# A change to a kernel

A Trainium2 kernel in Tile for eight cores. Each change is traced through the code before it is run; then its result is given, and at the end why.

## The inputs

From the reference program:

~~~python
kernel_name = 'mk_flamingo_gated_d1_seqx_r4_378b94'
~~~

The reference program's inputs, by name, type and shape, before any split over the cores:

~~~text
x: bfloat16 [16, 256, 256]
ctx_1024: bfloat16 [16, 256, 256]
g_xattn: bfloat16 [1]
g_ffn: bfloat16 [1]
L0_xattn_gamma_media: bfloat16 [256]
L0_xattn_beta_media: bfloat16 [256]
L0_xattn_gamma_lat: bfloat16 [256]
L0_xattn_beta_lat: bfloat16 [256]
L0_xattn_Wq: bfloat16 [256, 1024]
L0_xattn_bq: bfloat16 [1024]
L0_xattn_Wkv: bfloat16 [256, 2048]
L0_xattn_bkv: bfloat16 [2048]
L0_xattn_Wo: bfloat16 [1024, 256]
L0_xattn_bo: bfloat16 [256]
L0_ffn_Wg: bfloat16 [256, 8]
L0_ffn_bg: bfloat16 [8]
L0_ffn_W1: bfloat16 [8, 256, 1024]
L0_ffn_b1: bfloat16 [8, 1024]
L0_ffn_W2: bfloat16 [8, 1024, 256]
L0_ffn_b2: bfloat16 [8, 256]
~~~

## The kernel

This version passes the check below. Lines that stand in the diff are not repeated here, as marked.

~~~python
import numpy as np
from concourse import bass, mybir
AF = mybir.ActivationFunctionType
OP = mybir.AluOpType
# ... lines 5 to 10 stand in the diff
    s = (("core_a", "core_b", "hbm"), None, None)
    return {"x": s, "ctx_1024": s}
# ... lines 13 to 282 stand in the diff
~~~

## The check

Each version is built for the chip and then run in the instruction-level simulator with its race detector on. The run must end, and the outputs must be finite and agree with the reference within bounds. A version can fail by a data race, a semaphore race, a deadlock, NaN or inf, wrong values, a read of memory that it has not written, or a refusal by the build. The simulator fills memory that was never written with NaN and refuses most reads of bytes that still belong to an earlier tile. Tile gives a tile its slot at its first write; tiles of one tag take their slots in the order in which the code first writes them, while other ready work may be reordered; a deadlock over slots is found when the kernel is built. The race detector takes semaphore waits and drains, with what follows from them, as order. Queue order serves between TensorE's matmuls and transposes, except in the row-tile case below; on another engine it does not order a compute instruction's write after an earlier compute instruction's read, whatever the distance. It also counts as data races, when nothing orders them, two engines on one PSUM bank and 32-partition quadrant, reads included; two matmuls from different row tiles of one tiling mode into one bank and quadrant; and two Pool instructions in which different Q7 cores both read or both write the same 16 partitions, the cores being counted from each operand's start partition. A wait on an engine's compute instruction covers its earlier compute instructions. Most reads of SBUF or PSUM bytes last written under another tensor's name are refused, padding included.

## Change 1, to the kernel above

~~~diff
--- before.py
+++ after.py
@@ -5,6 +5,9 @@
 AX = mybir.AxisListType
 BF = mybir.dt.bfloat16
 F32 = mybir.dt.float32
+F16 = mybir.dt.float16
+I32 = mybir.dt.int32
+EN = mybir.EngineType
 EPS = 1e-5
 H, DH, D, INNER, E, F = 8, 128, 256, 1024, 8, 1024
 def input_shard_spec():
@@ -13,270 +16,520 @@
 def kernel(tc, ins, outs):
     nc = tc.nc
     ins = {k: v[(slice(None),) * len(v.shape)] for k, v in ins.items()}
-    x, ctx = ins["x"], ins["ctx_1024"]
-    Wq, Wkv, Wo = ins["L0_xattn_Wq"], ins["L0_xattn_Wkv"], ins["L0_xattn_Wo"]
-    W1, W2 = ins["L0_ffn_W1"], ins["L0_ffn_W2"]
     out = outs[0][:, :, :]
-    ident_np = np.eye(128, dtype=np.float32)
-    ident_d = nc.inline_tensor(ident_np, name="ident_c")
-    iota_d = nc.inline_tensor(np.tile(np.arange(8, dtype=np.float32), (128, 1)), name="iota8_c")
+    consts_np = np.concatenate([np.eye(128), np.triu(np.ones((128, 128)), 1),
+                                np.tile(np.arange(8), (128, 1))], axis=1).astype(np.float32)
+    consts_d = nc.inline_tensor(consts_np, name="consts_c")
+    iota1_d = nc.inline_tensor(np.tile(np.arange(1, 513, dtype=np.float16), (128, 1)), name="iota1_c")
     with (
         tc.sbuf_pool(name="const", bufs=1) as cp,
         tc.sbuf_pool(name="work", bufs=2) as wp,
+        tc.psum_pool(name="ps", bufs=2) as ps,
+        tc.manual_schedule(engines={EN.PE, EN.Activation, EN.DVE}),
     ):
-        def load_tokens(src, name):
-            t = cp.tile([128, 4, D], BF, name=name)
-            v = src.flatten_outer_dims().rearrange("(n p) d -> p n d", p=128)
-            nc.sync.dma_start(out=t[:], in_=v)
-            return t
-        xt = load_tokens(x, "xt")
-        ct = load_tokens(ctx, "ct")
-        ident = cp.tile([128, 128], F32, name="ident")
-        nc.scalar.dma_start(out=ident[:], in_=ident_d[:])
+        Kern(tc, nc, ins, out, cp, wp, ps, consts_d, iota1_d).run()
+class Kern:
+    def __init__(self, tc, nc, ins, out, cp, wp, ps, consts_d, iota1_d):
+        self.tc, self.nc, self.ins, self.out = tc, nc, ins, out
+        self.cp, self.wp, self.ps = cp, wp, ps
+        self.consts_d, self.iota1_d = consts_d, iota1_d
+    def big(self):
+        return self.ps.tile([128, 4, 256], F32, name="st", tag="st")
+    def od(self):
+        return self.ps.tile([128, 512], F32, name="od", tag="od")
+    def mm(self, shape, dt=F32):
+        return self.ps.tile(shape, dt, name="mm", tag="mm")
+    def load(self):
+        nc, cp, ins = self.nc, self.cp, self.ins
+        sp, act, pool = nc.sync, nc.scalar, nc.gpsimd
+        self.xt = [cp.tile([128, 2, D], BF, name=f"xt{b}") for b in range(2)]
+        self.ct = [cp.tile([128, 2, D], BF, name=f"ct{b}") for b in range(2)]
+        xv = ins["x"].rearrange("b (n p) d -> b p n d", p=128)
+        cv = ins["ctx_1024"].rearrange("b (n p) d -> b p n d", p=128)
+        sp.dma_start(out=self.xt[0][:], in_=xv[0])
+        act.dma_start(out=self.ct[0][:], in_=cv[0])
+        consts = cp.tile([128, 264], F32, name="consts")
+        sp.dma_start(out=consts[:], in_=self.consts_d[:])
+        self.ident, self.tri, self.iota8 = consts[:, 0:128], consts[:, 128:256], consts[:, 256:264]
         rows = cp.tile([128, 128], BF, name="rows")
         nc.vector.memset(rows[:], 0.0)
-        R = {}
+        self.R = {}
         r0 = 0
         for nm, n in (("L0_xattn_gamma_media", 2), ("L0_xattn_beta_media", 2), ("L0_xattn_gamma_lat", 2),
-                      ("L0_xattn_beta_lat", 2), ("L0_xattn_bq", 8), ("L0_xattn_bkv", 16), ("L0_ffn_b1", 64)):
+                      ("L0_xattn_beta_lat", 2), ("L0_xattn_bq", 8), ("L0_ffn_b1", 64), ("L0_ffn_b2", 16)):
             src = ins[nm]
             src = src.flatten() if len(src.shape) > 1 else src
-            nc.scalar.dma_start(out=rows[r0:r0 + n, :], in_=src.rearrange("(n p) -> n p", p=128))
-            R[nm] = r0
+            pool.dma_start(out=rows[r0:r0 + n, :], in_=src.rearrange("(n p) -> n p", p=128))
+            self.R[nm] = r0
             r0 += n
-        wq = cp.tile([128, 2, INNER], BF, name="wq")
-        nc.sync.dma_start(out=wq[:], in_=Wq.rearrange("(k p) n -> p k n", p=128))
-        wkv = cp.tile([128, 2, 2 * INNER], BF, name="wkv")
-        nc.sync.dma_start(out=wkv[:], in_=Wkv.rearrange("(k p) n -> p k n", p=128))
-        wo = cp.tile([128, 8, D], BF, name="wo")
-        nc.sync.dma_start(out=wo[:], in_=Wo.rearrange("(k p) n -> p k n", p=128))
-        bo = cp.tile([1, D], BF, name="bo")
-        nc.scalar.dma_start(out=bo[:], in_=ins["L0_xattn_bo"].rearrange("(o n) -> o n", o=1))
+        pool.dma_start(out=rows[r0:r0 + 8, :], in_=ins["L0_xattn_bkv"][INNER:2 * INNER].rearrange("(n p) -> n p", p=128))
+        self.R["bv"] = r0
+        self.rows = rows
+        self.wkv = cp.tile([128, 2, 2 * INNER], BF, name="wkv")
+        wkv = ins["L0_xattn_Wkv"].rearrange("(k p) n -> p k n", p=128)
+        self.wq = cp.tile([128, 2, INNER], BF, name="wq")
+        wq = ins["L0_xattn_Wq"].rearrange("(k p) n -> p k n", p=128)
+        sp.dma_start(out=self.wkv[:, :, 0:INNER], in_=wkv[:, :, 0:INNER])
+        act.dma_start(out=self.wq[:], in_=wq)
+        sp.dma_start(out=self.wkv[:, :, INNER:2 * INNER], in_=wkv[:, :, INNER:2 * INNER])
+        sp.dma_start(out=self.xt[1][:], in_=xv[1])
+        sp.dma_start(out=self.ct[1][:], in_=cv[1])
+        self.wo = cp.tile([128, 8, D], BF, name="wo")
+        sp.dma_start(out=self.wo[:], in_=ins["L0_xattn_Wo"].rearrange("(k p) n -> p k n", p=128))
         ga = cp.tile([128, 2], BF, name="ga")
-        nc.scalar.dma_start(out=ga[:, 0:1], in_=ins["g_xattn"].rearrange("(o n) -> o n", o=1).broadcast_to([128, 1]))
-        nc.scalar.dma_start(out=ga[:, 1:2], in_=ins["g_ffn"].rearrange("(o n) -> o n", o=1).broadcast_to([128, 1]))
+        for i, nm in enumerate(("g_xattn", "g_ffn")):
+            sp.dma_start(out=ga[:, i:i + 1], in_=ins[nm].rearrange("(o n) -> o n", o=1).broadcast_to([128, 1]))
+        self.bob = cp.tile([128, D], BF, name="bob")
+        sp.dma_start(out=self.bob[:], in_=ins["L0_xattn_bo"].rearrange("(o n) -> o n", o=1).broadcast_to([128, D]))
         bg = cp.tile([128, E], BF, name="bg")
-        nc.scalar.dma_start(out=bg[:], in_=ins["L0_ffn_bg"].rearrange("(o n) -> o n", o=1).broadcast_to([128, E]))
+        sp.dma_start(out=bg[:], in_=ins["L0_ffn_bg"].rearrange("(o n) -> o n", o=1).broadcast_to([128, E]))
         wg = cp.tile([128, 2, E], BF, name="wg")
-        nc.scalar.dma_start(out=wg[:], in_=ins["L0_ffn_Wg"].rearrange("(k p) n -> p k n", p=128))
-        b2 = cp.tile([E, D], BF, name="b2")
-        nc.scalar.dma_start(out=b2[:], in_=ins["L0_ffn_b2"])
-        iota8 = cp.tile([128, E], F32, name="iota8")
-        nc.scalar.dma_start(out=iota8[:], in_=iota_d[:])
-        w1, w2 = [], []
+        sp.dma_start(out=wg[:], in_=ins["L0_ffn_Wg"].rearrange("(k p) n -> p k n", p=128))
+        self.iota1 = cp.tile([128, 512], F16, name="iota1")
+        sp.dma_start(out=self.iota1[:], in_=self.iota1_d[:])
+        self.w1, self.w2 = [], []
         for e in range(E):
             a = cp.tile([128, 2, F], BF, name=f"w1_{e}")
-            nc.sync.dma_start(out=a[:], in_=W1[e].rearrange("(k p) n -> p k n", p=128))
-            w1.append(a)
-            b = cp.tile([128, 8, D], BF, name=f"w2_{e}")
-            nc.sync.dma_start(out=b[:], in_=W2[e].rearrange("(k p) n -> p k n", p=128))
-            w2.append(b)
-        identb = cp.tile([128, 128], BF, name="identb")
-        nc.vector.tensor_copy(identb[:], ident[:])
-        ones = cp.tile([1, 128], BF, name="ones")
-        nc.vector.memset(ones[:], 1.0)
-        tg = cp.tile([128, 2], F32, name="tg")
-        nc.scalar.activation(tg[:], ga[:], AF.Tanh)
-        wgf = cp.tile([128, 2, E], F32, name="wgf")
-        nc.gpsimd.tensor_copy(wgf[:], wg[:])
-        bgf = cp.tile([128, E], F32, name="bgf")
-        nc.gpsimd.tensor_copy(bgf[:], bg[:])
-        cols = cp.tile([128, 128], F32, name="cols")
-        x2 = cp.tile([128, 4, D], F32, name="x2")
-        scale = DH ** -0.5
-        def stats(src, mul, add, tag):
-            st = wp.tile([128, 6], F32, name="st", bufs=4)
-            nc.vector.bn_stats(st[:], src)
-            mv = wp.tile([128, 2], F32, name="mv", bufs=4)
-            nc.vector.bn_aggr(mv[:], st[:])
-            r = wp.tile([128, 1], F32, name="rs", bufs=4)
-            nc.vector.tensor_scalar(r[:], mv[:, 1:2], mul, add, OP.mult, OP.add)
-            nc.scalar.activation(r[:], r[:], AF.Ln)
-            nc.scalar.activation(r[:], r[:], AF.Exp, scale=-0.5)
-            return mv, r
-        with tc.sbuf_pool(name="att", bufs=1) as ap_, tc.sbuf_pool(name="awork", bufs=2) as awp:
-            kvT = ap_.tile([128, 2, 1024], BF, name="kvT")
-            qT = ap_.tile([128, H, 512], BF, name="qT")
-            kT = ap_.tile([128, H, 1024], BF, name="kT")
-            vv = ap_.tile([128, 8, INNER], BF, name="vv")
-            oT = ap_.tile([128, H, 512], BF, name="oT")
-            with tc.psum_pool(name="ps_a", bufs=2) as pp:
-                pc = pp.tile([128, 128], BF, name="pt", tag="pt")
-                nc.tensor.transpose(pc[:], rows[:], identb[:])
-                nc.vector.tensor_copy(cols[:], pc[:])
-                cs = cp.tile([128, 8], F32, name="cs")
-                nc.vector.tensor_scalar(cs[:], cols[:, R["L0_xattn_bq"]:R["L0_xattn_bq"] + 8], scale, None, OP.mult)
-                def col(nm, i):
-                    return cols[:, R[nm] + i:R[nm] + i + 1]
-                for b in range(2):
-                    for which, src in (("lat", xt), ("media", ct)):
-                        xh = wp.tile([128, 2, D], BF, name="xh", bufs=4)
-                        for i in range(2):
-                            n = 2 * b + i
-                            if which == "lat":
-                                mv, r = stats(src[:, n, :], 1.0 + EPS, EPS * EPS, "l")
-                            else:
-                                mv, r = stats(src[:, n, :], 1.0, EPS, "m")
-                            nc.vector.tensor_scalar(xh[:, i, :], src[:, n, :], mv[:, 0:1], r[:], OP.subtract, OP.mult)
-                        for k in range(2):
-                            pt = pp.tile([128, 256], BF, name="pt", tag="pt")
-                            for i in range(2):
-                                nc.tensor.transpose(pt[:, i * 128:(i + 1) * 128], xh[:, i, k * 128:(k + 1) * 128], identb[:])
-                            o = b * 512 + (256 if which == "lat" else 0)
-                            nc.vector.tensor_scalar(kvT[:, k, o:o + 256], pt[:], col(f"L0_xattn_gamma_{which}", k),
-                                                    col(f"L0_xattn_beta_{which}", k), OP.mult, OP.add)
-            with (
-                tc.psum_pool(name="ps_mm", bufs=2) as pmm,
-                tc.psum_pool(name="ps_sim", bufs=3) as psim,
-                tc.psum_pool(name="ps_pt", bufs=2) as ppt,
-                tc.psum_pool(name="ps_o", bufs=1) as po,
-            ):
-                lat2 = kvT[:].rearrange("p k (b t) -> p k b t", b=2)
-                flip = [0]
-                def evac(dst, src, bias):
-                    flip[0] ^= 1
-                    if bias is None:
-                        if flip[0]:
-                            nc.scalar.copy(dst, src)
-                        else:
-                            nc.vector.tensor_copy(dst, src)
+            sp.dma_start(out=a[:], in_=ins["L0_ffn_W1"][e].rearrange("(k p) n -> p k n", p=128))
+            self.w1.append(a)
+            w = cp.tile([128, 8, D], BF, name=f"w2_{e}")
+            sp.dma_start(out=w[:], in_=ins["L0_ffn_W2"][e].rearrange("(k p) n -> p k n", p=128))
+            self.w2.append(w)
+        self.identb = cp.tile([128, 128], BF, name="identb")
+        pool.tensor_copy(self.identb[:], self.ident)
+        self.trib = cp.tile([128, 128], BF, name="trib")
+        pool.tensor_copy(self.trib[:], self.tri)
+        self.onesb = cp.tile([128, 128], BF, name="onesb")
+        pool.memset(self.onesb[:], 1.0)
+        self.wgf = cp.tile([128, 2, E], F32, name="wgf")
+        pool.tensor_copy(self.wgf[:], wg[:])
+        self.bgf = cp.tile([128, E], F32, name="bgf")
+        pool.tensor_copy(self.bgf[:], bg[:])
+        nc.scalar.preload_act_table_set("natural_log_exp_and_others")
+        self.ga = ga
+        self.tg = cp.tile([128, 2], F32, name="tg")
+        self.cols = cp.tile([128, 128], F32, name="cols")
+        self.kvT = cp.tile([128, 2, 1024], BF, name="kvT")
+        self.vv = cp.tile([128, 8, INNER], BF, name="vv")
+        self.oT = cp.tile([128, H, 512], BF, name="oT")
+        self.xr = cp.tile([128, 4, D], F32, name="xr")
+        self.x2 = cp.tile([128, 4, D], F32, name="x2")
+        self.yT = [cp.tile([128, 2, 768], BF, name=f"yT{b}") for b in range(2)]
+        self.q, self.k, self.S_, self.PT_ = {}, {}, {}, {}
+    def col(self, nm, i, n=1):
+        return self.cols[:, self.R[nm] + i:self.R[nm] + i + n]
+    def make_cols(self):
+        nc = self.nc
+        pc = self.mm([128, 128], BF)
+        nc.tensor.transpose(pc[:], self.rows[:], self.identb[:])
+        nc.vector.tensor_copy(self.cols[:], pc[:])
+    def make_tg(self):
+        nc, tg = self.nc, self.tg
+        nc.scalar.activation(tg[:], self.ga[:], AF.Exp, scale=2.0)
+        nc.vector.tensor_scalar(tg[:], tg[:], 1.0, None, OP.add)
+        nc.vector.reciprocal(tg[:], tg[:])
+        nc.vector.tensor_scalar(tg[:], tg[:], -2.0, 1.0, OP.mult, OP.add)
+    def bo_fold(self):
+        nc = self.nc
+        bvb = self.cp.tile([128, 8, 128], BF, name="bvb")
+        nc.gpsimd.tensor_copy(bvb[:], self.cols[:, self.R["bv"]:self.R["bv"] + 8, None].broadcast_to([128, 8, 128]))
+        yield
+        p = self.mm([128, D])
+        for h in range(H):
+            nc.tensor.matmul(p[:], bvb[:, h, :], self.wo[:, h, :], start=h == 0, stop=h == 7)
+        t = self.cp.tile([128, D], F32, name="tbo")
+        nc.vector.tensor_tensor(t[:], p[:], self.bob[:], OP.add)
+        yield
+        for n in range(4):
+            nc.vector.scalar_tensor_tensor(self.xr[:, n, :], t[:], self.tg[:, 0:1], self.xt[n // 2][:, n % 2, :], OP.mult, OP.add)
+            if n % 2:
+                yield
+    def ln_steps(self, b):
+        nc, wp = self.nc, self.wp
+        srcs = [(self.xt[b], 0), (self.xt[b], 1), (self.ct[b], 0), (self.ct[b], 1)]
+        mv = wp.tile([128, 4, 2], F32, name="mv4")
+        for i, (t, n) in enumerate(srcs):
+            st = wp.tile([128, 6], F32, name="st6", bufs=4)
+            nc.vector.bn_stats(st[:], t[:, n, :])
+            nc.vector.bn_aggr(mv[:, i, :], st[:])
+            if i % 2:
+                yield
+        rs = wp.tile([128, 4], F32, name="rs4")
+        nc.vector.tensor_scalar(rs[:, 0:2], mv[:, 0:2, 1], 1.0 + EPS, EPS * EPS, OP.mult, OP.add)
+        nc.vector.tensor_scalar(rs[:, 2:4], mv[:, 2:4, 1], EPS, None, OP.add)
+        nc.scalar.activation(rs[:], rs[:], AF.Ln)
+        nc.scalar.activation(rs[:], rs[:], AF.Exp, scale=-0.5)
+        yield
+        xh = wp.tile([128, 4, D], BF, name="xh", bufs=1)
+        for i, (t, n) in enumerate(srcs):
+            nc.vector.tensor_scalar(xh[:, i, :], t[:, n, :], mv[:, i, 0:1], rs[:, i:i + 1], OP.subtract, OP.mult)
+            if i % 2:
+                yield
+        pt = self.mm([128, 2, 2, 256], BF)
+        for w, nm in enumerate(("lat", "media")):
+            for k in range(2):
+                for i in range(2):
+                    nc.tensor.transpose(pt[:, w, k, i * 128:(i + 1) * 128], xh[:, 2 * w + i, k * 128:(k + 1) * 128], self.identb[:])
+        for w, nm in enumerate(("lat", "media")):
+            for k in range(2):
+                o = b * 512 + (256 if nm == "lat" else 0)
+                nc.vector.tensor_scalar(self.kvT[:, k, o:o + 256], pt[:, w, k, :], self.col(f"L0_xattn_gamma_{nm}", k),
+                                        self.col(f"L0_xattn_beta_{nm}", k), OP.mult, OP.add)
+            yield
+    def proj_v(self, b, jt, c):
+        nc = self.nc
+        p = self.mm([128, 512])
+        o = b * 512 + jt * 128
+        for k in range(2):
+            nc.tensor.matmul(p[:], self.kvT[:, k, o:o + 128], self.wkv[:, k, INNER + c * 512:INNER + (c + 1) * 512],
+                             start=k == 0, stop=k == 1)
+        dst = self.vv[:, 4 * b + jt, c * 512:(c + 1) * 512]
+        if jt % 2:
+            nc.vector.tensor_copy(dst, p[:])
+        else:
+            nc.scalar.copy(dst, p[:])
+    def qk(self, u):
+        nc = self.nc
+        b, h = divmod(u, 8)
+        q = self.wp.tile([128, 256], BF, name="q", bufs=4)
+        k_ = self.wp.tile([128, 512], BF, name="k", bufs=4)
+        p = self.mm([128, 512])
+        for k in range(2):
+            nc.tensor.matmul(p[:], self.wkv[:, k, h * 128:(h + 1) * 128], self.kvT[:, k, b * 512:(b + 1) * 512],
+                             start=k == 0, stop=k == 1)
+        nc.scalar.copy(k_[:], p[:])
+        p = self.mm([128, 512])
+        for k in range(2):
+            nc.tensor.matmul(p[:, 0:256], self.wq[:, k, h * 128:(h + 1) * 128], self.kvT[:, k, b * 512 + 256:(b + 1) * 512],
+                             start=k == 0, stop=k == 1)
+        nc.vector.tensor_scalar(q[:], p[:, 0:256], self.col("L0_xattn_bq", h), None, OP.add)
+        self.q[u], self.k[u] = q, k_
+    def score(self, u):
+        nc = self.nc
+        q, k_ = self.q.pop(u), self.k.pop(u)
+        s = self.big()
+        for j in range(4):
+            nc.tensor.matmul(s[:, j, :], k_[:, j * 128:(j + 1) * 128], q[:], start=True, stop=True)
+        PT = self.wp.tile([128, 4, 256], BF, name="PT", bufs=3)
+        nc.scalar.activation(PT[:], s[:], AF.Exp, scale=DH ** -0.5)
+        self.PT_[u] = PT
+    def addup(self, u):
+        nc = self.nc
+        PT = self.PT_[u]
+        t1 = self.wp.tile([128, 2, 256], BF, name="t1", bufs=2)
+        nc.vector.tensor_tensor(t1[:], PT[:, 0:2, :], PT[:, 2:4, :], OP.add)
+        t2 = self.wp.tile([128, 256], BF, name="t2", bufs=2)
+        nc.vector.tensor_tensor(t2[:], t1[:, 0, :], t1[:, 1, :], OP.add)
+        self.S_[u] = t2
+    def av(self, u):
+        nc = self.nc
+        b, h = divmod(u, 8)
+        PT, t2 = self.PT_.pop(u), self.S_.pop(u)
+        o = self.od()
+        nc.tensor.matmul(o[:, 256:512], self.onesb[:], t2[:], start=True, stop=True)
+        for j in range(4):
+            nc.tensor.matmul(o[:, 0:256], self.vv[:, 4 * b + j, h * 128:(h + 1) * 128], PT[:, j, :], start=j == 0, stop=j == 3)
+        r = self.wp.tile([128, 256], F32, name="r", bufs=2)
+        nc.vector.reciprocal(r[:], o[:, 256:512])
+        nc.vector.tensor_tensor(self.oT[:, h, b * 256:(b + 1) * 256], o[:, 0:256], r[:], OP.mult)
+    def project_out(self, n):
+        nc = self.nc
+        p = self.mm([128, D])
+        for h in range(H):
+            nc.tensor.matmul(p[:], self.oT[:, h, n * 128:(n + 1) * 128], self.wo[:, h, :], start=h == 0, stop=h == 7)
+        nc.vector.scalar_tensor_tensor(self.x2[:, n, :], p[:], self.tg[:, 0:1], self.xr[:, n, :], OP.mult, OP.add)
+    def route(self, b):
+        nc, wp, cp = self.nc, self.wp, self.cp
+        x2 = self.x2
+        mv = wp.tile([128, 2, 2], F32, name="mv2")
+        for i in range(2):
+            st = wp.tile([128, 6], F32, name="st6", bufs=4)
+            nc.vector.bn_stats(st[:], x2[:, 2 * b + i, :])
+            nc.vector.bn_aggr(mv[:, i, :], st[:])
+        rs = wp.tile([128, 2], F32, name="rs2")
+        nc.vector.tensor_scalar(rs[:], mv[:, :, 1], EPS, None, OP.add)
+        nc.scalar.activation(rs[:], rs[:], AF.Ln)
+        nc.scalar.activation(rs[:], rs[:], AF.Exp, scale=-0.5)
+        yield
+        xn = wp.tile([128, 2, D], F32, name="xn", bufs=1)
+        xnb = wp.tile([128, 2, D], BF, name="xnb")
+        for i in range(2):
+            nc.vector.tensor_scalar(xn[:, i, :], x2[:, 2 * b + i, :], mv[:, i, 0:1], rs[:, i:i + 1], OP.subtract, OP.mult)
+        nc.gpsimd.tensor_copy(xnb[:], xn[:])
+        self.xnb = xnb
+        yield
+        t = self.mm([128, 2, 256])
+        for i in range(2):
+            for k in range(2):
+                nc.tensor.transpose(t[:, k, i * 128:(i + 1) * 128], xn[:, i, k * 128:(k + 1) * 128], self.ident)
+        xnT = wp.tile([128, 2, 256], F32, name="xnT")
+        nc.scalar.copy(xnT[:], t[:])
+        yield
+        g = self.mm([128, 2, E])
+        for i in range(2):
+            for k in range(2):
+                nc.tensor.matmul(g[:, i, :], xnT[:, k, i * 128:(i + 1) * 128], self.wgf[:, k, :], start=k == 0, stop=k == 1)
+        gs = wp.tile([128, 2, E], F32, name="gs")
+        nc.vector.tensor_tensor(gs[:], g[:], self.bgf[:, None, :].broadcast_to([128, 2, E]), OP.add)
+        nc.vector.tensor_scalar(gs[:], gs[:], 1.0 / (1.0 + 1e-6), None, OP.mult)
+        mx = wp.tile([128, 2, 8], F32, name="mx")
+        ix = wp.tile([128, 2, 8], mybir.dt.uint32, name="ix")
+        for i in range(2):
+            nc.vector.max(mx[:, i, :], gs[:, i, :])
+        for i in range(2):
+            nc.vector.max_index(ix[:, i, :], mx[:, i, :], gs[:, i, :])
+        yield
+        ixf = wp.tile([128, 2, 2], F32, name="ixf")
+        nc.vector.tensor_copy(ixf[:], ix[:, :, 0:2])
+        OH = wp.tile([128, 2, 2, E], F32, name="OH")
+        nc.vector.tensor_tensor(OH[:], self.iota8[:, None, None, :].broadcast_to([128, 2, 2, E]),
+                                ixf[:, :, :, None].broadcast_to([128, 2, 2, E]), OP.is_equal)
+        M = wp.tile([128, 2, E], BF, name="M")
+        nc.vector.tensor_tensor(M[:], OH[:, :, 0, :], OH[:, :, 1, :], OP.add)
+        dw = wp.tile([128, 2], F32, name="dw")
+        nc.vector.tensor_tensor(dw[:], mx[:, :, 0], mx[:, :, 1], OP.subtract)
+        w12 = wp.tile([128, 2, 2], F32, name="w12")
+        if b == 0:
+            nc.scalar.activation(dw[:], dw[:], AF.Exp, scale=-1.0)
+            nc.vector.tensor_scalar(w12[:, :, 1], dw[:], 1.0, None, OP.add)
+            nc.vector.reciprocal(w12[:, :, 0], w12[:, :, 1])
+        else:
+            nc.scalar.activation(dw[:], dw[:], AF.Tanh, scale=0.5)
+            nc.vector.tensor_scalar(w12[:, :, 0], dw[:], 0.5, 0.5, OP.mult, OP.add)
+        yield
+        C = self.mm([128, 3, E])
+        for i in range(2):
+            nc.tensor.matmul(C[:, 2, :], self.onesb[:], M[:, i, :], start=i == 0, stop=i == 1)
+        nc.tensor.matmul(C[:, 0, :], self.trib[:], M[:, 0, :], start=True, stop=True)
+        nc.tensor.matmul(C[:, 1, :], self.onesb[:], M[:, 0, :], start=True, stop=False)
+        nc.tensor.matmul(C[:, 1, :], self.trib[:], M[:, 1, :], start=False, stop=True)
+        ci = cp.tile([128, 16], I32, name=f"ci{b}")
+        nc.vector.tensor_scalar(ci[:, 0:8], C[:, 2, :], 1.0, None, OP.max)
+        N = wp.tile([128, E], F32, name="N")
+        nc.vector.tensor_copy(N[:], C[:, 2, :])
+        inc = wp.tile([128, E], F32, name="inc")
+        nc.vector.tensor_tensor_scan(inc[:], self.onesb[:, 0:E], N[:], 0.0, OP.mult, OP.add)
+        base = wp.tile([128, E], F32, name="base")
+        nc.vector.tensor_tensor(base[:], inc[:], N[:], OP.subtract)
+        nc.vector.tensor_copy(ci[:, 8:16], base[:])
+        pos1 = cp.tile([128, 2, E], F32, name=f"pos1_{b}")
+        nc.vector.scalar_tensor_tensor(pos1[:], C[:, 0:2, :], 1.0, M[:], OP.add, OP.mult)
+        self.pos1, self.ci = pos1, ci
+        yield
+        sl = wp.tile([128, 2, E], F32, name="sl")
+        nc.vector.scalar_tensor_tensor(sl[:], C[:, 0:2, :], 1.0, base[:, None, :].broadcast_to([128, 2, E]), OP.add, OP.add)
+        so = wp.tile([128, 2, 2, E], F32, name="so")
+        nc.vector.tensor_tensor(so[:], OH[:], sl[:, :, None, :].broadcast_to([128, 2, 2, E]), OP.mult)
+        s12 = wp.tile([128, 2, 2], F32, name="s12")
+        nc.vector.tensor_reduce(s12[:], so[:], AX.X, OP.add)
+        nc.vector.tensor_scalar(w12[:, :, 1], w12[:, :, 0], -1.0, 1.0, OP.mult, OP.add)
+        nc.vector.tensor_scalar(w12[:], w12[:], self.tg[:, 1:2], None, OP.mult)
+        Ps = wp.tile([128, 2, 512], BF, name="Ps")
+        for i in range(2):
+            Pw = wp.tile([128, 2, 512], BF, name="Pw", bufs=1)
+            for c in range(2):
+                nc.gpsimd.tensor_scalar(Pw[:, c, :], self.iota1[:], s12[:, i, c:c + 1], w12[:, i, c:c + 1], OP.is_equal, OP.mult)
+            nc.gpsimd.tensor_tensor(Ps[:, i, :], Pw[:, 0, :], Pw[:, 1, :], OP.add)
+        self.Ps = Ps
+        yield
+    def load_regs(self, b):
+        nc = self.nc
+        _, vals = nc.values_load_multi_w_load_instructions(
+            self.ci[0:1, 0:E], engines=[EN.PE, EN.Activation, EN.DVE], min_val=1, max_val=256,
+            skip_runtime_bounds_check_because="counts over 256 tokens, clamped to at least 1")
+        _, bases = nc.values_load_multi_w_load_instructions(
+            self.ci[0:1, E:2 * E], engines=[EN.DVE], min_val=0, max_val=512,
+            skip_runtime_bounds_check_because="exclusive sums of counts that add up to 512")
+        return vals, bases
+    def moves(self, b, e, vals):
+        nc = self.nc
+        n = vals[e]
+        par = e % 2
+        pe, act, dve = nc.tensor, nc.scalar, nc.vector
+        r = {"pe": pe.shape_register(par), "a": act.shape_register(par), "p": dve.shape_register(2 * par), "x": dve.shape_register(2 * par + 1)}
+        pe.move_shape([r["pe"]], [[(1, n)]])
+        act.move_shape([r["a"]], [[(1, n)]])
+        dve.move_shape([r["p"], r["x"]], [[(1, n)], [(1, n), (256, 2)]])
+        return r
+    def ffn_start(self, b):
+        self.vals, self.bases = self.load_regs(b)
+        st = dict(b=b, vals=self.vals, bases=self.bases, r={}, xs={}, hT={}, pos1=self.pos1, xnb=self.xnb)
+        self.gather(st, 0)
+        return st
+    def gather(self, st, e):
+        nc, wp = self.nc, self.wp
+        r = st["r"][e] = self.moves(st["b"], e, st["vals"])
+        P = wp.tile([128, 2, 256], BF, name="Pm", bufs=2)
+        for i in range(2):
+            nc.vector.tensor_scalar(P[:, i, :].shape_from_register(r["p"]), self.iota1[:, 0:256].shape_from_register(r["p"]),
+                                    st["pos1"][:, i, e:e + 1], None, OP.is_equal)
+        xg = self.mm([128, 2, 256])
+        for k in range(2):
+            for i in range(2):
+                nc.tensor.matmul(xg[:, k, :].shape_from_register(r["pe"]), st["xnb"][:, i, k * 128:(k + 1) * 128],
+                                 P[:, i, :].shape_from_register(r["pe"]), start=i == 0, stop=i == 1)
+        xs = wp.tile([128, 2, 256], BF, name="xs", bufs=2)
+        nc.vector.tensor_copy(xs[:].shape_from_register(r["x"]), xg[:].shape_from_register(r["x"]))
+        st["xs"][e] = xs
+    def up(self, st, e, half):
+        nc, wp = self.nc, self.wp
+        r = st["r"][e]
+        if half == 0:
+            st["hT"][e] = wp.tile([128, 8, 256], BF, name="hT", bufs=2)
+        hT, xs = st["hT"][e], st["xs"][e]
+        p = self.big()
+        for m in range(4):
+            mm = half * 4 + m
+            for k in range(2):
+                nc.tensor.matmul(p[:, m, :].shape_from_register(r["pe"]), self.w1[e][:, k, mm * 128:(mm + 1) * 128],
+                                 xs[:, k, :].shape_from_register(r["pe"]), start=k == 0, stop=k == 1)
+        for m in range(4):
+            mm = half * 4 + m
+            nc.scalar.activation(hT[:, mm, :].shape_from_register(r["a"]), p[:, m, :].shape_from_register(r["a"]), AF.Silu,
+                                 bias=self.col("L0_ffn_b1", e * 8 + mm))
+    def down(self, st, e):
+        nc, tc = self.nc, self.tc
+        r, hT, b = st["r"][e], st["hT"].pop(e), st["b"]
+        o = self.od()
+        y = o[:].rearrange("p (k n) -> p k n", k=2)
+        for dm in range(2):
+            for m in range(8):
+                nc.tensor.matmul(y[:, dm, :].shape_from_register(r["pe"]), self.w2[e][:, m, dm * 128:(dm + 1) * 128],
+                                 hT[:, m, :].shape_from_register(r["pe"]), start=m == 0, stop=m == 7)
+        yT = self.yT[b]
+        for dm in range(2):
+            nc.vector.tensor_scalar(yT[:, dm, bass.ds(st["bases"][e], 256)], y[:, dm, :], self.col("L0_ffn_b2", e * 2 + dm), None, OP.add)
+    def ptrans(self, b):
+        nc, wp = self.nc, self.wp
+        Ps = self.Ps
+        pt = self.mm([128, 4, 256], BF)
+        for c in range(4):
+            for i in range(2):
+                nc.tensor.transpose(pt[:, c, i * 128:(i + 1) * 128], Ps[:, i, c * 128:(c + 1) * 128], self.identb[:])
+        self.PsT = wp.tile([128, 4, 256], BF, name="PsT")
+        nc.vector.tensor_copy(self.PsT[:], pt[:])
+    def combine(self, b, PsT):
+        nc, wp = self.nc, self.wp
+        yT = self.yT[b]
+        pt = self.mm([128, 4, 256], BF)
+        for c in range(4):
+            for k in range(2):
+                nc.tensor.transpose(pt[:, c, k * 128:(k + 1) * 128], yT[:, k, c * 128:(c + 1) * 128], self.identb[:])
+        ys = wp.tile([128, 4, 256], BF, name="ys")
+        for c in range(2):
+            (nc.vector.tensor_copy if c else nc.scalar.copy)(ys[:, 2 * c:2 * c + 2, :], pt[:, 2 * c:2 * c + 2, :])
+        mine = self.cp.tile([128, 2, D], BF, name=f"mine{b}")
+        yield
+        for i in range(2):
+            p = self.od()
+            for c in range(4):
+                nc.tensor.matmul(p[:, 0:D], PsT[:, c, i * 128:(i + 1) * 128], ys[:, c, :], start=c == 0, stop=c == 3)
+            nc.vector.tensor_tensor(mine[:, i, :], p[:, 0:D], self.x2[:, 2 * b + i, :], OP.add)
+        self.send(b, mine)
+        yield
+    def send(self, b, mine):
+        tc, nc = self.tc, self.nc
+        every = self.cp.tile([128, 8, 2, D], BF, name=f"every{b}")
+        with tc.collective(replica_groups=[list(range(8))], shared_outs=[every[:]], sems=1) as cc:
+            (recv,) = cc.sems
+            cc.remote_dma_broadcast_einops(every[:], mine[:], remote_sem=recv, repeat="R p n f -> S p R n f")
+            cc.wait_inc(recv, 16, acquire=[every[:]])
+        ov = self.out.rearrange("(r c) (n p) d -> c p r n d", c=2, p=128)
+        for n in range(2):
+            nc.sync.dma_start(out=ov[b][:, :, n, :], in_=every[:, :, n, :])
+    def run(self):
+        nc = self.nc
+        self.load()
+        for b in range(2):
+            nc.gpsimd.memset(self.yT[b][:], 0.0)
+        def step(*gens):
+            for g in gens:
+                next(g, None)
+        ln0, ln1 = self.ln_steps(0), self.ln_steps(1)
+        for _ in range(5):
+            step(ln0)
+        self.make_cols()
+        for _ in range(5):
+            step(ln0)
+        for u in range(2):
+            self.qk(u)
+        self.score(0)
+        for jt in range(4):
+            self.proj_v(0, jt, 0)
+        self.score(1)
+        self.qk(2)
+        self.addup(0)
+        self.make_tg()
+        fold = self.bo_fold()
+        rt = None
+        vq = [(0, jt, 1) for jt in range(4)] + [(1, jt, c) for c in range(2) for jt in range(4)]
+        for u in range(16):
+            if u + 2 < 16:
+                self.score(u + 2)
+            if u + 1 < 16:
+                self.addup(u + 1)
+            self.av(u)
+            if u + 3 < 16:
+                self.qk(u + 3)
+            for _ in range(2 if u < 4 else 1):
+                if vq:
+                    self.proj_v(*vq.pop(0))
+            if u < 4:
+                step(ln1, ln1)
+                if u == 3:
+                    step(ln1, ln1)
+            elif u < 8:
+                step(fold)
+            if u == 8:
+                self.project_out(0)
+                self.project_out(1)
+                rt = self.route(0)
+            elif u > 8:
+                step(rt)
+        st0 = None
+        self.project_out(2)
+        self.project_out(3)
+        for _ in rt:
+            pass
+        st0 = self.ffn_start(0)
+        Ps0 = self.Ps
+        rt = self.route(1)
+        step(rt)
+        PsT = {}
+        st = st0
+        comb = None
+        for b in range(2):
+            for e in range(E):
+                self.up(st, e, 0)
+                if e + 1 < E:
+                    self.gather(st, e + 1)
+                self.up(st, e, 1)
+                if b == 0:
+                    step(rt)
+                if e == 0 and b == 1:
+                    self.down(prev, E - 1)
+                    comb = self.combine(0, PsT[0])
+                if e > 0:
+                    self.down(st, e - 1)
+                if e == 2 and b == 1:
+                    step(comb)
+                if e == 3 and b == 1:
+                    step(comb)
+                if e == 4:
+                    if b == 0:
+                        P1 = self.Ps
+                        self.Ps = Ps0
+                        self.ptrans(0)
+                        PsT[0] = self.PsT
+                        self.Ps = P1
                     else:
-                        if flip[0]:
-                            nc.scalar.activation(dst, src, AF.Identity, bias=bias)
-                        else:
-                            nc.vector.tensor_scalar(dst, src, bias, None, OP.add)
-                def proj_v(jt):
-                    for c in range(2):
-                        p = pmm.tile([128, 512], F32, name="mm", tag="mm")
-                        for k in range(2):
-                            nc.tensor.matmul(p[:], kvT[:, k, jt * 128:(jt + 1) * 128],
-                                             wkv[:, k, INNER + c * 512:INNER + (c + 1) * 512], start=k == 0, stop=k == 1)
-                        evac(vv[:, jt, c * 512:(c + 1) * 512], p[:], None)
-                def proj_qk(h):
-                    p = pmm.tile([128, 512], F32, name="mm", tag="mm")
-                    for k in range(2):
-                        nc.tensor.matmul(p[:], wq[:, k, h * 128:(h + 1) * 128], lat2[:, k, :, 256:512],
-                                         start=k == 0, stop=k == 1)
-                    nc.vector.tensor_scalar(qT[:, h, :], p[:], scale, cs[:, h:h + 1], OP.mult, OP.add)
-                    for b in range(2):
-                        p = pmm.tile([128, 512], F32, name="mm", tag="mm")
-                        for k in range(2):
-                            nc.tensor.matmul(p[:], wkv[:, k, h * 128:(h + 1) * 128], kvT[:, k, b * 512:(b + 1) * 512],
-                                             start=k == 0, stop=k == 1)
-                        evac(kT[:, h, b * 512:(b + 1) * 512], p[:], col("L0_xattn_bkv", h))
-                def attend(b, h):
-                    pt = ppt.tile([128, 4, 256], BF, name="ptT", tag="ptT")
-                    for it in range(2):
-                        s = psim.tile([128, 512], F32, name="sim", tag="sim")
-                        q0 = b * 256 + it * 128
-                        nc.tensor.matmul(s[:], qT[:, h, q0:q0 + 128], kT[:, h, b * 512:(b + 1) * 512], start=True, stop=True)
-                        nm = wp.tile([128, 1], F32, name="nm", bufs=4)
-                        nc.vector.tensor_reduce(nm[:], s[:], AX.X, OP.max, negate=True)
-                        P = awp.tile([128, 512], BF, name="P", bufs=4)
-                        sm = wp.tile([128, 1], F32, name="sm", bufs=4)
-                        nc.scalar.activation(P[:], s[:], AF.Exp, bias=nm[:], accum_out=sm[:])
-                        Pn = awp.tile([128, 512], BF, name="Pn", bufs=4)
-                        rc = wp.tile([128, 1], F32, name="rc", bufs=4)
-                        nc.vector.reciprocal(rc[:], sm[:])
-                        nc.gpsimd.tensor_scalar(Pn[:], P[:], rc[:], None, OP.mult)
-                        for j in range(4):
-                            nc.tensor.transpose(pt[:, j, it * 128:(it + 1) * 128], Pn[:, j * 128:(j + 1) * 128], identb[:])
-                    PT = awp.tile([128, 4, 256], BF, name="PT", bufs=3)
-                    nc.vector.tensor_copy(PT[:], pt[:])
-                    o = po.tile([128, 256], F32, name="o", tag="o")
-                    for j in range(4):
-                        nc.tensor.matmul(o[:], vv[:, b * 4 + j, h * 128:(h + 1) * 128], PT[:, j, :], start=j == 0, stop=j == 3)
-                    nc.vector.tensor_scalar(oT[:, h, b * 256:(b + 1) * 256], o[:], col("L0_xattn_bkv", 8 + h), None, OP.add)
-                def project_out(n):
-                    p = pmm.tile([128, 512], F32, name="mm", tag="mm")
-                    nc.tensor.matmul(p[:, 0:256], ones[:], bo[:], start=True, stop=False)
-                    for h in range(H):
-                        nc.tensor.matmul(p[:, 0:256], oT[:, h, n * 128:(n + 1) * 128], wo[:, h, :], start=False, stop=h == 7)
-                    nc.vector.scalar_tensor_tensor(x2[:, n, :], p[:, 0:256], tg[:, 0:1], xt[:, n, :], OP.mult, OP.add)
-                for jt in range(4):
-                    proj_v(jt)
-                for h in range(H):
-                    proj_qk(h)
-                    attend(0, h)
-                    if h % 2 == 1:
-                        proj_v(4 + h // 2)
-                project_out(0)
-                project_out(1)
-                for h in range(H):
-                    attend(1, h)
-                project_out(2)
-                project_out(3)
-        with tc.sbuf_pool(name="ffn", bufs=1) as fp:
-            xn = fp.tile([128, 4, D], F32, name="xn")
-            xnT = fp.tile([128, 2, 512], F32, name="xnT")
-            xnTb = fp.tile([128, 2, 512], BF, name="xnTb")
-            wts = fp.tile([128, 4, E], F32, name="wts")
-            acc = fp.tile([128, 4, D], F32, name="acc")
-            with tc.psum_pool(name="ps_g", bufs=2) as pg:
-                for n in range(4):
-                    mv, r = stats(x2[:, n, :], 1.0, EPS, "f")
-                    nc.vector.tensor_scalar(xn[:, n, :], x2[:, n, :], mv[:, 0:1], r[:], OP.subtract, OP.mult)
-                    for k in range(2):
-                        t = pg.tile([128, 128], F32, name="tt", tag="tt")
-                        nc.tensor.transpose(t[:], xn[:, n, k * 128:(k + 1) * 128], ident[:])
-                        nc.vector.tensor_copy(xnT[:, k, n * 128:(n + 1) * 128], t[:])
-                        nc.scalar.copy(xnTb[:, k, n * 128:(n + 1) * 128], t[:])
-                    g = pg.tile([128, E], F32, name="g", tag="g")
-                    for k in range(2):
-                        nc.tensor.matmul(g[:], xnT[:, k, n * 128:(n + 1) * 128], wgf[:, k, :], start=k == 0, stop=k == 1)
-                    gs = wp.tile([128, E], F32, name="gs")
-                    nc.vector.tensor_tensor(gs[:], g[:], bgf[:], OP.add)
-                    nc.vector.tensor_scalar(gs[:], gs[:], 1.0 / (1.0 + 1e-6), None, OP.mult)
-                    mx = wp.tile([128, 8], F32, name="mx")
-                    ix = wp.tile([128, 8], mybir.dt.uint32, name="ix")
-                    nc.vector.max(mx[:], gs[:])
-                    nc.vector.max_index(ix[:], mx[:], gs[:])
-                    ixf = wp.tile([128, 2], F32, name="ixf")
-                    nc.vector.tensor_copy(ixf[:], ix[:, 0:2])
-                    ev = wp.tile([128, 1], F32, name="ev")
-                    nc.vector.tensor_tensor(ev[:], mx[:, 1:2], mx[:, 0:1], OP.subtract)
-                    nc.scalar.activation(ev[:], ev[:], AF.Exp)
-                    a = wp.tile([128, 2], F32, name="aw")
-                    nc.vector.tensor_scalar(a[:, 1:2], ev[:], 1.0, None, OP.add)
-                    nc.vector.reciprocal(a[:, 0:1], a[:, 1:2])
-                    nc.vector.tensor_tensor(a[:, 1:2], a[:, 0:1], ev[:], OP.mult)
-                    o1 = wp.tile([128, E], F32, name="o1")
-                    nc.vector.tensor_scalar(o1[:], iota8[:], ixf[:, 0:1], a[:, 0:1], OP.is_equal, OP.mult)
-                    o2 = wp.tile([128, E], F32, name="o2")
-                    nc.vector.tensor_scalar(o2[:], iota8[:], ixf[:, 1:2], a[:, 1:2], OP.is_equal, OP.mult)
-                    nc.vector.tensor_tensor(wts[:, n, :], o1[:], o2[:], OP.add)
-                    wb = wp.tile([128, E], BF, name="wb")
-                    nc.vector.tensor_copy(wb[:], wts[:, n, :])
-                    wT = pg.tile([E, 128], BF, name="wT", tag="wT")
-                    nc.tensor.transpose(wT[:], wb[:], identb[:])
-                    wTs = wp.tile([E, 128], BF, name="wTs")
-                    nc.vector.tensor_copy(wTs[:], wT[:])
-                    pb = pg.tile([128, D], F32, name="pb", tag="pb")
-                    nc.tensor.matmul(pb[:], wTs[:], b2[:], start=True, stop=True)
-                    nc.vector.tensor_copy(acc[:, n, :], pb[:])
-            with (
-                tc.psum_pool(name="ps_h", bufs=4) as ph,
-                tc.psum_pool(name="ps_y", bufs=4) as py,
-            ):
-                for e in range(E):
-                    hT = wp.tile([128, 8, 512], BF, name="hT", bufs=2)
-                    for m in range(8):
-                        p = ph.tile([128, 512], F32, name="hp", tag="hp")
-                        for k in range(2):
-                            nc.tensor.matmul(p[:], w1[e][:, k, m * 128:(m + 1) * 128], xnTb[:, k, :], start=k == 0, stop=k == 1)
-                        nc.scalar.activation(hT[:, m, :], p[:], AF.Silu, bias=col("L0_ffn_b1", e * 8 + m))
-                    for n in range(4):
-                        y = py.tile([128, D], F32, name="y", tag="y")
-                        for m in range(8):
-                            nc.tensor.matmul(y[:], hT[:, m, n * 128:(n + 1) * 128], w2[e][:, m, :], start=m == 0, stop=m == 7)
-                        nc.vector.scalar_tensor_tensor(acc[:, n, :], y[:], wts[:, n, e:e + 1], acc[:, n, :], OP.mult, OP.add)
-            mine = fp.tile([128, 4, D], BF, name="mine")
-            every = fp.tile([128, 8, 4, D], BF, name="every")
-            for n in range(4):
-                nc.vector.scalar_tensor_tensor(mine[:, n, :], acc[:, n, :], tg[:, 1:2], x2[:, n, :], OP.mult, OP.add)
-            with tc.collective(replica_groups=[list(range(8))], shared_outs=[every[:]], sems=1) as cc:
-                (recv,) = cc.sems
-                cc.remote_dma_broadcast_einops(every[:], mine[:], remote_sem=recv, repeat="R p n f -> S p R n f")
-                cc.wait_inc(recv, 16, acquire=[every[:]])
-            ov = out.flatten_outer_dims().rearrange("(r n p) d -> p (r n) d", p=128, n=4)
-            nc.sync.dma_start(out=ov, in_=every[:].rearrange("p r n d -> p (r n) d"))
+                        self.ptrans(1)
+                        PsT[1] = self.PsT
+            if b == 0:
+                for _ in rt:
+                    pass
+                prev = st
+                st = self.ffn_start(1)
+        self.down(st, E - 1)
+        for _ in self.combine(1, PsT[1]):
+            pass
~~~

### Trace

1. Hunks in order.
- Constants: adds `F16`, `I32`, `EN`.
- Pools: one PSUM pool with tags `st`, `od`, `mm`, two buffers each; manual order on PE, Activation and DVE.
- `load`: separate `xt`/`ct` per batch, `consts`, `rows` with `bv` at the end, all weights, persistent `kvT`, `vv`, `oT`, `xr`, `x2`, `yT`.
- Attention: transposed scores `st`, `PT`, sums by ones matmul, `od` halves.
- `route`: counts, bases, slots, `ci`, `pos1`, `Ps`.
- FFN: shape registers by `par = e % 2`, `gather`, `up`, `down` with count n, `yT` written at a base held in a register.
- `combine`/`send`: one broadcast per batch, one semaphore each.
- `run`: interleaves all of it by generators.

2. PSUM space. `st` is 4 x 256 x 4 = 4096 B, two banks, times 2 is four banks. `od` is 2048 B, two banks in all. The largest `mm` is [128,512] F32 or [128,4,256] BF, 2048 B, two banks. The sum is eight of eight, so it fits.

3. SBUF space, bytes per partition. Const: w1 and w2 65536, wkv 8192, wq 4096, wo 4096, vv 16384, oT 8192, kvT 4096, xr and x2 8192, xt and ct 4096, yT 6144, every 16384, mine 2048, consts 1056, rows 256, bob 512, iota1 1024, three BF squares 768, cols 512, bvb 2048, tbo 1024, small ones 480: 155136. Work: q 2048, k 4096, PT 6144, t1 2048, t2 1024, r 2048, xh 2048, xn 2048, xnb 2048, xnT 4096, Ps 4096, Pw 2048, Pm 2048, xs 2048, hT 8192, PsT 4096, ys 4096, small ones 1920: 56192. The total is 211328. The Trainium skill gives about 208 KiB usable. It fits by about 1,500 B, on these sums.

4. Attention slots. At trip u, `score(u + 2)` runs before `av(u)`. PT of u, u+1 and u+2 live together: three, and `bufs=3`. `addup(u + 1)` runs before `av(u)`: two t2, `bufs=2`. At u = 13 `score(15)` uses q and k from `qk(15)`, issued at u = 12. V projection: four c=0 tiles come first, then two per trip at u = 0..3 and one at u = 4..7, 12 in all. Does `av(0)` need c = 1? Head 0 reads columns 0:128, which is c = 0. Head 4 reads c = 1 at u = 4, filled at u = 0 and 1. Batch 1 needs its V at u = 8; the last entry is popped at u = 7. This closes.

5. Accumulation in `od`. The sum matmul starts and ends a group in columns 256:512 before the group in 0:256 opens. The later start clears bits only, not data. In `down`, dm=0 finishes before dm=1 starts, likewise. In `route`, C's three groups also run one after another. This closes.

6. Does C, held across a yield, block `mm`? In route(0) C is made at u = 14 and read last at u = 15; no `qk` or `proj_v` remains between. In route(1) C is made at e = 4 and last read at e = 5; `ptrans(0)` and `gather(6)` take `mm` tiles between. If slots come from whichever is free, both use the other slot in turn. Only a strict rotation would make `gather(6)` wait on C while its `xs` copy precedes C's last read on DVE. Allocation from the free pool closes it, though this is a residual risk.

7. FFN registers. `moves` uses `par = e % 2` and `pe.move_shape([r["pe"]], [[(1, n)]])`. The loop order is `up(st, e, 0)`, `gather(st, e + 1)`, `up(st, e, 1)`, `down(st, e - 1)`. Can a register be rewritten while it is still wanted? Take b = 0.
- `ffn_start`: gather(0), PE register 0 = n0.
- e = 0: up(0,0), gather(1) puts n1 in register 1, up(0,1) uses register 0. Correct, and no down.
- e = 1: up(1,0) uses register 1. gather(2) puts n2 in register 0. up(1,1) uses register 1. Then `down(st, 0)` takes `st["r"][0]["pe"]`, register 0, which now holds n2.
PE order is manual, so the move precedes down's matmuls. Down of expert 0 therefore streams n2 columns.

8. Consequence for hT. `up` wrote `hT[:, mm, :].shape_from_register(r["a"])` with the Activation register, n0 columns. If n2 > n0, down's matmuls read hT columns n0..n2-1 that nobody wrote in that tile; the first hT slot holds memory never written. If n2 < n0, columns are missing from y. A middle trip, e = 4: gather(5) rewrites register 1 before down(3), the same fault. At e = 7 there is no gather(8), so down(6) finds n6. At b = 1, e = 0, gather(1) of batch 1 rewrites register 1 before `down(prev, 7)`.

9. Is y at least filled where DVE reads it? Matmuls write `y[:, dm, :].shape_from_register(r["pe"])`. The reader is `nc.vector.tensor_scalar(yT[:, dm, bass.ds(st["bases"][e], 256)], y[:, dm, :], ...)`, a full 256 columns. Counts of eight experts add up to 512, so they cannot all be 256; at most two can be. For any count below 256, the tail columns are not written by this `od` tile. The slot's last writers there are `av` tiles: the sum matmul in 256:512 and the AV group in 0:256, all 512 columns. The read covers bytes of an earlier tile, which the check refuses. Nothing clears `o` first: `o = self.od()` is followed straight by the matmuls.

10. Would the tail have been harmless numerically? Base e + 256 covers later slots, and later experts overwrite them in DVE order; past column 512, `combine` reads nothing. So only the read itself is at fault, and it still happens. The base maximum 512 + 256 = 768 stays within `yT`.

11. Remaining places. `Ps0` is saved; at b = 0, e = 4, `self.Ps` is still `Ps0`, and route(1) replaces it at e = 5, so `ptrans(1)` gets the right tile. `combine(0)` starts at e = 2 of batch 1, after `down(prev, 7)`. `send` has separate `every` tiles and one semaphore per collective, waiting for 16 before the store. These close.

12. Weighing. The full-width read of `y` comes at the first `down` of almost any routing and does not depend on schedule. Even before it, the reused shape register can make the PE read unwritten hT. Both are reads of bytes the tile did not write. A slot cycle at C or a build refusal is less likely. The forecast is a refused read of stale or unwritten memory.

Verdict before the run: it reads memory that it has not written, or goes out of bounds (chance of passing: 4 in 100).

### Result

The version read memory that it had not written, or went out of bounds.

~~~text
concourse.bass_interp.WorkerFailure: Worker process crashed during simulation: 1 (exit code 1), 2 (exit code 1), 3 (exit code 1), 4 (exit code 1), 5 (exit code 1), 6 (exit code 1), 7 (exit code 1), 8 (exit code 1)
Worker 1 raised RuntimeError: Attempt to read data for sbuf tensor kvT_188 (id: 43) accessed memory that's uninitialized
(The other workers' errors are in this exception's `raised`, and on stderr.)
~~~

## Trying a fix

The message names `kvT_188`, read unwritten; step 4 missed this. `vq` holds four batch-0 tiles, then batch 1. `range(2 if u < 4 else 1)` empties the first four at u = 0 and 1, so `proj_v(1, 0, 0)` at u = 2 reads columns 512:640. Four `ln1` steps have run by then, while media columns 512:768 are written in the seventh, at u = 3. The repair keeps the order and pauses the pops at u = 2 and 3: two each at u = 4..7 make the eight, before `av(8)`. The same slip, reading more than is written, stands in `down`: steps 7 to 9 give the rewritten PE register and the 256-wide read of `y`. Three registers by running expert number keep g-1, g and g+1 apart across batches; clearing `o` defines the tail.

~~~diff
--- before.py
+++ after.py
@@ -347,5 +347,5 @@
         par = e % 2
         pe, act, dve = nc.tensor, nc.scalar, nc.vector
-        r = {"pe": pe.shape_register(par), "a": act.shape_register(par), "p": dve.shape_register(2 * par), "x": dve.shape_register(2 * par + 1)}
+        r = {"pe": pe.shape_register((b * E + e) % 3), "a": act.shape_register(par), "p": dve.shape_register(2 * par), "x": dve.shape_register(2 * par + 1)}
         pe.move_shape([r["pe"]], [[(1, n)]])
         act.move_shape([r["a"]], [[(1, n)]])
@@ -392,4 +392,5 @@
         r, hT, b = st["r"][e], st["hT"].pop(e), st["b"]
         o = self.od()
+        nc.vector.memset(o[:], 0.0)
         y = o[:].rearrange("p (k n) -> p k n", k=2)
         for dm in range(2):
@@ -472,5 +473,5 @@
             if u + 3 < 16:
                 self.qk(u + 3)
-            for _ in range(2 if u < 4 else 1):
+            for _ in range(0 if u in (2, 3) else 2):
                 if vq:
                     self.proj_v(*vq.pop(0))
~~~

All batch-1 V projections now follow the last `ln1` step and precede `av(8)`. Each `down` keeps its own count, and its full-width read finds zeros past it, which later experts overwrite. Space does not grow. The `memset` is the first write of `o` in DVE order, after the slot's earlier DVE reads, so no slot cycle is expected. The risk lies in the long, so far unexecuted FFN and send part, and in a third PE shape register. Chance of passing: 60 in 100.

The patched version passed the check.

The pass confirms that the delayed pops close the `kvT` fault; the patched version was not run on a chip. The patch cures it and keeps the interleaving. The register and `memset` hunks were not tested alone, so the runs do not prove them. The `memset` makes each `down`'s first matmul wait for a DVE write; limiting the read of `y` by a DVE shape register is another place to mend. The words "which later experts overwrite" hold only for columns of `yT` below 512, where the tail first receives the bias added to the zeros; a tail past column 512 may stay, and `combine` does not read it.

## Why change 1 failed

The deciding rule, that a read needs an earlier write, comes from the message and the code's order. Before the change, the loop over both batches filled `kvT` ahead of the first `proj_v`, so no projection could overtake its layer norm.

A chip would be harmed (not run): the transposes that feed those columns follow the matmuls on TensorE, where the Trainium skill's TensorE page says matmuls complete in program order, so `vv` would hold garbage.

The trace in hindsight. The forecast named the right kind of failure but rested on a wrong cause: step 12 weighed the FFN's reads, and the attention phase fails first.

Step 4 is false in "This closes": it counted the pops of `vq` correctly, 12 by u = 7, but did not compare them with the calls of `ln1`.

Steps 7 to 9 name two later faults that the failing run did not reach. The patched version has neither by the code: `(b * E + e) % 3` keeps each PE count until its `down`, and `o` is cleared before its matmuls. No run showed either fault.

Step 6's residual risk did not come about: a deadlock over slots is found when the kernel is built, and the failing version was built and stopped only in the simulation.

To carry over. When projections are drained from a queue while a generator makes their input, count for each trip how many generator calls have run before the first read, and which call writes those columns.
